# Pair node blocks from block 1 onward: one single-block output group instead of three, with the early schedule of all engines rearranged

A Trainium2 kernel in raw Bass, reviewed for correctness before it was run.

## The reference

~~~python
import numpy as np
import jax
import jax.numpy as jnp
def _softmax(x, axis=-1):
    return jax.nn.softmax(x, axis=axis)
def _gelu(x):
    return jax.nn.gelu(x, approximate=True)
def _silu(x):
    return jax.nn.silu(x)
def _sigmoid(x):
    return jax.nn.sigmoid(x)
def _layernorm(x, axis=-1, eps=1e-05):
    m = jnp.mean(x, axis=axis, keepdims=True)
    v = jnp.var(x, axis=axis, keepdims=True)
    return (x - m) / jnp.sqrt(v + eps)
def _scatter_add(tgt, idx, src, axis=0):
    return tgt.at[idx].add(src)
def _segment_sum(src, seg, n):
    return jax.ops.segment_sum(src, seg, n)
kernel_name = 'mk_gnn_preln_d1_gnn_r8_a14c38'
def setup_inputs(seed: int=0):
    np.random.seed(seed)
    _w = jnp.asarray
    def _rec_inputs():
        import jax
        import jax.numpy as jnp
        _gk = jax.random.key(seed)
        x = -0.000202 + 1 * jax.random.normal(jax.random.fold_in(_gk, 1), (6250, 128), jnp.float32)
        _s = jax.random.randint(jax.random.fold_in(_gk, 2), (50000,), 0, 6250, jnp.int32)
        _d = jax.random.randint(jax.random.fold_in(_gk, 3), (50000,), 0, 6250, jnp.int32)
        _loop = jnp.arange(6250, dtype=jnp.int32)
        src = jnp.concatenate([_s, _d, _loop])
        dst = jnp.concatenate([_d, _s, _loop])
        _o = jnp.argsort(dst, stable=True)
        src = src[_o]
        dst = dst[_o]
        edge_attr_128 = -8.16379e-05 + 0.999858 * jax.random.normal(jax.random.fold_in(_gk, 12), (106250, 128), jnp.float32)
        return (x, src, dst, edge_attr_128)
    x, src, dst, edge_attr_128 = _rec_inputs()
    def _L0_gnn_setup():
        import jax, jax.numpy as jnp
        import numpy as np
        N_NODES = 6250
        N_EDGES = 100000
        F_X = 128
        F_E = 128
        HIDDEN = 512
        F_OUT = 128
        key = jax.random.key(seed)
        k1, k2, k3, k4, k5, k6 = jax.random.split(key, 6)
        nodes = jax.random.normal(k1, (N_NODES, F_X), dtype=jnp.float32)
        edge_attr = jax.random.normal(k2, (N_EDGES, F_E), dtype=jnp.float32)
        senders = jax.random.randint(k3, (N_EDGES,), 0, N_NODES, dtype=jnp.int32)
        receivers = jax.random.randint(k4, (N_EDGES,), 0, N_NODES, dtype=jnp.int32)
        W1 = jax.random.normal(k5, (F_E + F_X, HIDDEN), dtype=jnp.float32) * (1.0 / np.sqrt(F_E + F_X))
        b1 = jnp.zeros((HIDDEN,), dtype=jnp.float32)
        W2 = jax.random.normal(k6, (HIDDEN, F_OUT), dtype=jnp.float32) * (1.0 / np.sqrt(HIDDEN))
        b2 = jnp.zeros((F_OUT,), dtype=jnp.float32)
        return {'nodes': nodes, 'edge_attr': edge_attr, 'senders': senders, 'receivers': receivers, 'W1': W1, 'b1': b1, 'W2': W2, 'b2': b2}
    _L0_gnn_all = _L0_gnn_setup()
    _L0_gnn_in = {k: v for k, v in _L0_gnn_all.items() if k in ('W1', 'b1', 'W2', 'b2')}
    del _L0_gnn_all
    return {'x': x, 'src': src, 'dst': dst, 'edge_attr_128': edge_attr_128, 'L0_gnn_W1': _L0_gnn_in['W1'], 'L0_gnn_b1': _L0_gnn_in['b1'], 'L0_gnn_W2': _L0_gnn_in['W2'], 'L0_gnn_b2': _L0_gnn_in['b2']}
def reference(x, src, dst, edge_attr_128, L0_gnn_W1, L0_gnn_b1, L0_gnn_W2, L0_gnn_b2):
    import jax
    import jax.numpy as jnp
    def _L0_gnn_ref(nodes, edge_attr, senders, receivers, W1, b1, W2, b2):
        import jax, jax.numpy as jnp
        import numpy as np
        N_NODES = 6250
        N_EDGES = 100000
        F_X = 128
        F_E = 128
        HIDDEN = 512
        F_OUT = 128
        agg = jax.ops.segment_sum(edge_attr, receivers, num_segments=N_NODES)
        x = jnp.concatenate([agg, nodes], axis=1)
        h = jax.nn.relu(x @ W1 + b1)
        return h @ W2 + b2
    h = jnp.maximum(_layernorm(x, axis=-1), 0.0)
    x = x + _L0_gnn_ref(h, edge_attr_128, src, dst, L0_gnn_W1, L0_gnn_b1, L0_gnn_W2, L0_gnn_b2)
    return x
_drawn_inputs = setup_inputs
def setup_inputs(seed=0):
    import zlib
    import numpy as np
    out = dict(_drawn_inputs(seed))
    spreads = {'L0_gnn_b1': (0.0, 0.1), 'L0_gnn_b2': (0.0, 0.1)}
    factors = {}
    for name, (base, spread) in spreads.items():
        noise = np.random.default_rng([zlib.crc32(name.encode()), seed]).standard_normal(out[name].shape)
        drawn = base * np.exp(spread * noise) if base else spread * noise
        out[name] = jnp.asarray(drawn.astype(out[name].dtype))
    for name, factor in factors.items():
        out[name] = (out[name] * factor).astype(out[name].dtype)
    return out
~~~

## The kernel before

This version passed the check below.

Parts that the change does not touch are left out, as marked.

~~~python
from contextlib import ExitStack
import concourse.bass as bass
from concourse import mybir
P = 128
F32 = mybir.dt.float32
F32R = mybir.dt.float32r
I32 = mybir.dt.int32
ALU = mybir.AluOpType
ACT = mybir.ActivationFunctionType
AX_X = mybir.AxisListType.X
G = 3
CHUNK = P * G
W = 32
TILES = 4
ROUND = TILES * CHUNK
RING = 8
HOTS = 8
BLOCK = 2 * P
SLACK = 3 * CHUNK
WIDE = 512
CLEARS = 8
def graph_layer(nc, x, dst, edge_attr, W1, b1, W2, b2, out):
    N, F = x.shape
    E = edge_attr.shape[0]
    H = W1.shape[1]
    HT = H // P
    MEAN = E // N
    FULL = E // CHUNK
    REST = E - FULL * CHUNK
    GR = 7
    KREST = REST // GR
    NR = FULL // TILES
    NROUNDS = NR + 1
    NB = -(-N // BLOCK)
    NLAST = N - (NB - 1) * BLOCK
    NWIDE = -(-(N + W) // WIDE)
    CC = FULL - 2 * P
    assert F == P and H == HT * P and HT == 4 and E == MEAN * N
    assert FULL % TILES == 0 and REST == KREST * GR and 0 < KREST <= P and 0 < CC <= P
    assert NLAST % 2 == 0 and NB % 2 == 1
    def rounds_by(b):
        if b >= NB - 1:
            return NROUNDS
        need = MEAN * BLOCK * (b + 1) + SLACK
        return min(-(-need // ROUND), NR)
    for b in range(NB - 1):
        assert ROUND * rounds_by(b) - SLACK >= MEAN * BLOCK * (b + 1) or rounds_by(b) == NROUNDS
    ROUNDS = [list(range(rounds_by(b - 1) if b else 0, rounds_by(b))) for b in range(NB)]
    assert max(len(r) for r in ROUNDS) <= 4
    def chunks_of(r):
        return [FULL] if r == NR else list(range(r * TILES, (r + 1) * TILES))
    def chunks_by(b):
        return min(rounds_by(b) * TILES, FULL) + (rounds_by(b) == NROUNDS)
    def width(b):
        return NLAST // 2 if isinstance(b, int) and b == NB - 1 else P
    ONES = 3
    NS = (NB + ONES) // 2
    assert (NB - ONES) % 2 == 0
    def blocks_of(s):
        if isinstance(s, int) and s < ONES:
            return [s]
        return [s * 2 - ONES, s * 2 - ONES + 1]
    def start_of(s):
        return s * BLOCK if isinstance(s, int) and s < ONES else s * (2 * BLOCK) - ONES * BLOCK
    def group_of(b):
        return b if b < ONES else (b + ONES) // 2
    def group1(k):
        b = k - 1
        return group_of(b) if b >= 0 and blocks_of(group_of(b))[-1] == b else None
    def group2(k):
        return group1(k - 1)
    EARLY = ONES
    FLAG = 19
    assert group1(FLAG) is not None and group2(FLAG) is None
    def cols_of(s):
        return sum(2 * width(b) for b in blocks_of(s))
    def alone(s):
        return isinstance(s, int) and s < ONES
    def place(b):
        first = BLOCK if b >= ONES and (b - ONES) % 2 else 0
        return slice(first, first + 2 * width(b))
    with ExitStack() as ctx:
        def sb(name, shape, dt=F32):
            return ctx.enter_context(nc.sbuf_tensor(name, shape, dt))
        def sem(name):
            return ctx.enter_context(nc.semaphore(name))
# ... lines 87 to 113 left out
        agg_lo = sb("agg_lo", [P, 2 * BLOCK], F32R)
        w2 = sb("w2", [P, HT, F])
        b1_row = sb("b1_row", [HT, P])
        b1_col = sb("b1_col", [P, HT])
        b2_all = sb("b2_all", [P, F])
        negmean = sb("negmean", [P, 2, 2])
# ... lines 120 to 125 left out
        xn = sb("xn", [P, 2, 2, F])
        hidden = sb("hidden", [P, HT, 2 * BLOCK])
        outrow = sb("outrow", [P, 2, 2 * F])
        early = hidden[:, :, :].rearrange("p t n -> p (t n)").bitcast(I32)
# ... lines 130 to 141 left out
        bank = [ctx.enter_context(nc.psum_tensor(f"bank{i}", [P, 512], F32)) for i in range(8)]
# ... lines 143 to 150 left out
        misc_ps = bank[5][:, 384:512]
        b1_ps = hid_ps[3][:, 0:HT]
        b2_ps = hid_ps[3][:, P:2 * P]
        def rows_of(s):
            if alone(s):
                return outrow[:, s % 2:s % 2 + 1, :]
            return outrow_2 if isinstance(s, int) and (s - ONES) % 2 == 0 else outrow[:, :, :]
        def hidden_of(s, t):
            if alone(s):
# ... lines 160 to 196 left out
        residual_ready = sem("residual_ready")
        b1_ready = sem("b1_ready")
        ones_ready = sem("ones_ready")
        b2_spread = sem("b2_spread")
        b2_ready = sem("b2_ready")
        w1_hi_ready = sem("w1_hi_ready")
        w1_ready = sem("w1_ready")
# ... lines 204 to 208 left out
        hidden_summed = sem("hidden_summed")
        hidden_ready = sem("hidden_ready")
        out_summed = sem("out_summed")
        out_added = sem("out_added")
        last_summed = sem("last_summed")
        last_added = sem("last_added")
        over_read = sem("over_read")
        stored_one = [sem(f"stored_one{i}") for i in range(2)]
        stored_pair = [sem(f"stored_pair{i}") for i in range(2)]
        stored_last = sem("stored_last")
# ... lines 219 to 237 left out
        def _(sp):
            def load(r):
                if r >= RING:
                    sp.wait_ge(round_summed, r - RING + 1)
                slot = r % RING
                if r == NR:
                    sp.dma_start(edges[0:KREST, slot, 0:GR * F], rest_v).then_inc(edges_landed[slot], 16)
                else:
                    sp.dma_start(edges[:, slot, :].rearrange("p (t n) -> p t n", t=TILES),
                                 rounds_v[:, r, :, :]).then_inc(edges_landed[slot], 16)
            def load_x(b):
                if b - 3 >= 4:
                    sp.wait_ge(x_landed[b % 4], 16 * ((b - 3) // 4))
                sp.dma_start(xs[:, b, :], x_v[:, b, :]).then_inc(x_landed[b % 4], 16)
            def load_w1(half):
                sp.dma_start(w1[:, half, :], W1[half * P:(half + 1) * P, :]).then_inc(w1_landed[half], 16)
            def store(n, s):
                sp.wait_ge(out_added, n + 1)
                bs, rows = blocks_of(s), rows_of(s)
                first_pass = isinstance(n, int) and n < NS
                if isinstance(s, int) and s == NS - 1:
                    done = stored_last if first_pass else stored
                    sp.dma_start(out_v[:, bs[0], :], rows[:, 0, :]).then_inc(done, 16)
                    sp.wait_ge(last_added, 1 if first_pass else 2)
                    sp.dma_start(out_last_v, rows[0:width(NB - 1), 1, :]).then_inc(done, 16)
                elif len(bs) == 1:
                    done = stored_one[s % 2] if first_pass else stored
                    sp.dma_start(out_v[:, s, :], rows[:, 0, :]).then_inc(done, 16)
                else:
                    done = stored_pair[(s - ONES) % 2] if first_pass else stored
                    sp.dma_start(out_v[:, bass.ds(bs[0], 2), :], rows).then_inc(done, 16)
            sp.dma_start(dstA[:, :], dst[0:P * CHUNK].rearrange("(c e) -> c e", e=CHUNK)).then_inc(dst_landed[0], 16)
            load(0)
            load_w1(1)
            sp.dma_start(xs[:, 1:3, :], x_v[:, 1:3, :]).then_inc(x_next_landed, 16)
            for r in range(1, 4):
                load(r)
            load_w1(0)
            load(4)
            load(5)
            load_x(3)
            load(6)
            sp.dma_start(w2[:, :, :], W2.rearrange("(t p) f -> p t f", p=P)).then_inc(w2_landed, 16)
            load(7)
            for k in range(NB):
                if k + 4 < NB - 1:
                    load_x(k + 4)
                if k + 4 == NB - 1:
                    sp.dma_start(xs[0:NLAST // 2, NB - 1, :], x_last_v).then_inc(x_last_landed, 16)
                early = k <= EARLY + 1
                if early and group2(k - 1) is not None:
                    store(group2(k - 1), group2(k - 1))
                for r in ROUNDS[k]:
                    if r + RING < NROUNDS:
                        load(r + RING)
                if not early and group2(k - 1) is not None:
                    store(group2(k - 1), group2(k - 1))
            store(NS - 2, NS - 2)
            sp.wait_ge(flag_ready, 1)
            again = sp.value_load(flag[0:1, 0:1], min_val=0, max_val=1)
            store(NS - 1, NS - 1)
            for i in range(2):
                sp.wait_ge(stored_one[i], 16 * ((ONES + 1 - i) // 2))
                sp.wait_ge(stored_pair[i], 16 * ((NS - 1 - ONES + 1 - i) // 2))
            sp.wait_ge(stored_last, 32)
            with sp.If(again > 0):
                with sp.Fori(0, FULL) as c:
                    sp.wait_ge(wide_summed, c * NWIDE + 1)
                    sp.dma_start(edges[:, 0:1, 0:G * F], chunks_v[:, bass.ds(c, 1), :]).then_inc(wide_landed, 16)
                sp.wait_ge(wide_summed, FULL * NWIDE + 1)
                sp.dma_start(edges[0:KREST, 0, 0:GR * F], rest_v).then_inc(wide_landed, 16)
                for s in range(ONES):
                    store(NS + s, s)
                with sp.Fori(ONES, NS - 1) as s:
                    store(NS + s, s)
                store(2 * NS - 1, NS - 1)
                sp.wait_ge(stored, 16 * (NS + 1))
        @block.gpsimd
        def _(pool):
            def spread(b):
                w, par = width(b), b % 2
                pool.wait_ge(stats_ready, b + 1)
                if b >= 2:
                    pool.wait_ge(xn_ready, b - 1)
                nc.gpsimd.tensor_scalar(var[0:w, par, :], meanvar[0:w, par, :, 1], 1e-5, None,
                                        ALU.add).then_inc(var_ready, 1)
                nc.gpsimd.tensor_scalar(negmean[0:w, par, :], meanvar[0:w, par, :, 0], -1.0, None,
                                        ALU.mult).then_inc(var_ready, 1)
                pool.wait_ge(var_ready, 2 * b + 2)
# ... lines 327 to 341 left out
            n = NWIDE * WIDE // CLEARS
            def clear(first, last):
                for i in range(first, last):
                    nc.gpsimd.memset(aggT[:, i * n:(i + 1) * n], 0.0).then_inc(agg_cleared, 1)
            clear(0, 2)
# ... lines 347 to 353 left out
        def _(act):
# ... lines 355 to 382 left out
            def round_agg(b, added, halves, n):
                act.wait_ge(agg_added, added)
                if not (isinstance(n, int) and n == 0):
                    act.wait_ge(hidden_summed, n * HT)
                nc.scalar.activation(agg_hi[:, halves].rearrange("f (j p) -> f j p", j=2),
                                     aggT[:, bass.ds(b * BLOCK, halves.stop - halves.start)
                                          ].rearrange("f (p j) -> f j p", j=2), ACT.Copy).then_inc(agg_hi_ready, 1)
            def relu(n, s):
                cols = cols_of(s)
                for t in range(HT):
                    act.wait_ge(hidden_summed, n * HT + t + 1)
                    if t == 0 and not (isinstance(n, int) and n == 0):
                        act.wait_ge(out_summed, n)
                    nc.scalar.activation(hidden[:, t, 0:cols], hidden_of(s, t), ACT.Relu,
                                         bias=b1_col[:, t:t + 1]).then_inc(hidden_ready, 1)
            def round_w1(half):
                act.wait_ge(w1_landed[half], 16)
# ... lines 400 to 407 left out
            act.wait_ge(b2_spread, 1)
            nc.scalar.activation(b1_col[:, :], b1_ps, ACT.Copy).then_inc(b1_ready, 1)
            nc.scalar.activation(b2_all[:, :], b2_ps, ACT.Copy).then_inc(b2_ready, 1)
            copy_sums(0)
            round_w1(0)
            normalise(2)
            act.wait_ge(b1_ready, 1)
            for k in range(1, NB):
                early = k <= EARLY
                if k >= 3:
                    h_out(k)
                if not early:
                    copy_sums(k)
                round_agg(k - 1, chunks_by(k - 1), place(k - 1), group_of(k - 1))
                if group1(k) is not None:
                    relu(group1(k), group1(k))
                if k == 1:
# ... lines 425 to 433 left out
            with act.If(again > 0):
                act.wait_ge(wide_added, FULL * NWIDE + NWIDE + 1)
                def again_group(n, s):
                    if not (isinstance(n, int) and n == NS):
                        act.wait_ge(stored, 16 * (n - NS))
                    for i, b in enumerate(blocks_of(s)):
                        round_agg(b, FULL + 1, slice(i * BLOCK, i * BLOCK + 2 * width(b)), n)
                    relu(n, s)
                for s in range(ONES):
                    again_group(NS + s, s)
                with act.Fori(ONES, NS - 1) as s:
                    again_group(NS + s, s)
                again_group(2 * NS - 1, NS - 1)
        @block.vector
        def _(dve):
# ... lines 449 to 466 left out
            def stats(b):
                w, par = width(b), b % 2
                if b == 0:
                    dve.wait_ge(x_first_landed, 16)
                elif b < 3:
                    dve.wait_ge(x_next_landed, 16)
                elif b == NB - 1:
                    dve.wait_ge(x_last_landed, 16)
                else:
# ... lines 476 to 484 left out
            def add_b2(b):
                w = width(b)
                dve.wait_ge(xn_ready, b + 1)
                if b == 0:
                    dve.wait_ge(b2_ready, 1)
                r = xs[0:w, b, :].rearrange("p (j f) -> p j f", j=2)
                nc.vector.tensor_tensor(r, r, b2_all[0:w, :].unsqueeze(1).to_broadcast([w, 2, F]),
                                        ALU.add).then_inc(residual_ready, 1)
            def rest_of_h(b):
                w = width(b)
                dve.wait_ge(hT_hi_ready, b + 1)
                cols = slice(b * BLOCK, b * BLOCK + 2 * w)
                nc.vector.tensor_tensor(hT_lo[:, cols], tr_ps[:, 0:2 * w], hT_hi[:, cols].bitcast(F32),
                                        ALU.subtract).then_inc(hT_lo_ready, 1)
            def rest_of_agg(n, b, halves):
                dve.wait_ge(agg_hi_ready, n + 1)
                split = lambda t: t.rearrange("f (j p) -> f j p", j=2)
                nc.vector.tensor_tensor(split(agg_lo[:, halves]),
                                        aggT[:, bass.ds(b * BLOCK, halves.stop - halves.start)
                                             ].rearrange("f (p j) -> f j p", j=2),
                                        split(agg_hi[:, halves].bitcast(F32)), ALU.subtract).then_inc(agg_lo_ready, 1)
            def finish(n, s):
                bs = blocks_of(s)
                dve.wait_ge(out_summed, n + 1)
                if isinstance(n, int):
                    dve.wait_ge(residual_ready, min(bs[-1] + 1, NB))
                    if len(bs) == 1 and 2 <= n < ONES:
                        dve.wait_ge(stored_one[n % 2], 16 * (n // 2))
                    if n == ONES + 1:
                        dve.wait_ge(stored_one[0], 16 * ((ONES + 1) // 2))
                        dve.wait_ge(stored_one[1], 16 * (ONES // 2))
                    if ONES + 2 <= n < NS:
                        dve.wait_ge(stored_pair[(n - ONES) % 2], 16 * ((n - ONES) // 2))
                rows = rows_of(s)
                if isinstance(s, int) and s == NS - 1:
                    w = width(bs[1])
                    nc.vector.tensor_tensor(rows[:, 0, :], out_ps[:, 0:2 * F], xs[:, bs[0], :],
                                            ALU.add).then_inc(out_added, 1)
                    dve.wait_ge(last_summed, 1 if n < NS else 2)
                    nc.vector.tensor_tensor(rows[0:w, 1, :], last_ps[0:w, 0:2 * F], xs[0:w, bs[1], :],
                                            ALU.add).then_inc(last_added, 1)
                    return
                if len(bs) == 1:
                    ins = nc.vector.tensor_tensor(rows[:, 0, :], out_ps[:, 0:2 * F], xs[:, s, :], ALU.add)
                else:
                    ins = nc.vector.tensor_tensor(rows, out_ps[:, :].rearrange("p (b f) -> p b f", b=2),
                                                  xs[:, bass.ds(bs[0], 2), :], ALU.add)
                ins.then_inc(out_added, 1)
            def load_bases(k):
                first, last = (chunks_by(k - 1) if k else 0), chunks_by(k)
                _, bases = nc.values_load_multi_w_load_instructions(
                    base_tab[0:1, first:last], engines=[dve.engine], min_val=0, max_val=N - 1,
                    skip_runtime_bounds_check_because="clamped when written")
                return bases
            def add_sums(k, bases):
                first, last = (chunks_by(k - 1) if k else 0), chunks_by(k)
                dve.wait_ge(sums_turned, k + 1)
                if k:
                    dve.wait_ge(agg_added, first)
                order = list(range(first, last, 2)) + list(range(first + 1, last, 2))
                for n, c in enumerate(order):
                    if c == first + 1:
                        dve.wait_ge(agg_added, first + n)
                    win = aggT[:, bass.ds(bases[c - first], W)]
                    at = (c - first) * W
                    nc.vector.tensor_tensor(win, turn_ps[:, at:at + W], win, ALU.add).then_inc(agg_added, 1)
            def relative(i, d, col, rel):
                dve.wait_ge(dst_landed[i], 16)
                link(nc.vector.tensor_copy(col[:, 0:1], d[:, 0:1]))
                nc.vector.tensor_scalar(rel[:, :], d[:, :], col[:, 0:1], None, ALU.subtract).then_inc(rel_ready, 1)
            def turned_ab(i, done, first=0, last=P):
                nc.vector.tensor_copy(
                    relT[:, i * P + first:i * P + last, :].rearrange("p c g -> p g c"),
                    rel_ps[i][:, 0:G * P].rearrange("p (g c) -> p g c", c=P)[:, :, first:last]).then_inc(done, 1)
            def turned_cd(done):
                nc.vector.tensor_copy(relT[:, 2 * P:FULL, :].rearrange("p c g -> p g c"),
# ... lines 561 to 570 left out
            def overrun_limit(col, lim):
                if lim is None:
                    link(nc.vector.tensor_scalar(col[:, 3:4], col[:, 0:1], float(-MEAN), float(FULL * CHUNK - SLACK),
                                                 ALU.mult, ALU.add))
# ... lines 575 to 593 left out
                                    ALU.min).then_inc(bases_ready, 1)
            build(2)
            build(3)
            turned_ab(0, rel_copied, 4 * TILES, P)
            relative(2, dstC, colC, relC)
            relative(3, dstD, colD, relD)
            rest_of_h(1)
            dve.wait_ge(rel_turned, 2)
            turned_ab(1, rel_copied)
            stats(2)
            dve.wait_ge(rel_copied, 2)
            build(4)
            dve.wait_ge(bases_ready, 1)
            bases = load_bases(0)
            for k in range(1, NB):
                if k == 1:
                    dve.wait_ge(agg_cleared, CLEARS)
                add_sums(k - 1, bases)
                if k == 1:
                    rest_of_w1(0)
                if k >= 3:
                    rest_of_h(k)
                rest_of_agg(k - 1, k - 1, place(k - 1))
                if 2 <= k <= EARLY:
                    finish(group2(k), group2(k))
                if k == 1:
                    build(5)
                    build(6)
                    dve.wait_ge(rel_turned, 3)
                    dve.wait_ge(bases_turned, 2)
                    turned_cd(rel_copied)
                    nc.vector.tensor_scalar(base_tab[:, P:FULL], row_ps[0:1, P:FULL], 0.0, float(N - 1), ALU.max,
                                            ALU.min).then_inc(bases_ready, 1)
                    nc.vector.tensor_scalar(base_tab[:, FULL:FULL + 1], colD[:, 0:1], 0.0, float(N - 1), ALU.max,
                                            ALU.min).then_inc(bases_ready, 1)
                    dve.wait_ge(rel_copied, 5)
                    build(7)
                    build(8)
                elif k == 2:
                    build(9)
                if 2 <= k < NB - 1:
                    for r in ROUNDS[k + 1]:
                        build(r)
                if k + 2 < NB:
                    stats(k + 2)
                add_b2(k - 1)
                if k == 6:
# ... lines 641 to 658 left out
                if k == 15:
                    overrun_top(colD, relD)
                    overrun_low(colD, relD)
                if k == 16:
                    overrun_limit(colD, None)
                if k == 17:
                    apart = w1[0:1, 0, 0:FULL - 1]
                    link(nc.vector.tensor_tensor(apart, base_tab[:, 2:FULL + 1], base_tab[:, 0:FULL - 1],
                                                 ALU.subtract))
                    link(nc.vector.tensor_reduce(over[:, 2:3], apart, AX_X, ALU.min))
                    link(nc.vector.tensor_scalar(over[:, 2:3], over[:, 2:3], -1.0, float(W), ALU.mult, ALU.add))
                if k == FLAG:
                    dve.wait_ge(overrun_turned, 1)
                    nc.vector.tensor_reduce(over[:, 0:1], row_ps[0:1, 0:FULL], AX_X, ALU.max).then_inc(over_read, 1)
                    dve.wait_ge(overrun_ready, 4)
                    link(nc.vector.tensor_copy(over[:, 1:2], colD[:, 5:6]))
                    dve.wait_ge(over_read, 1)
                    link(nc.vector.tensor_reduce(colD[:, 6:7], over[:, :], AX_X, ALU.max))
                    nc.vector.tensor_scalar(flag[:, :], colD[:, 6:7], 0.0, None, ALU.is_gt).then_inc(flag_ready, 1)
                if k == 1:
                    rest_of_h(2)
                    dve.wait_ge(bases_ready, 3)
                bases = load_bases(k)
                if k > EARLY and group2(k) is not None:
                    finish(group2(k), group2(k))
            add_sums(NB - 1, bases)
            rest_of_agg(NB - 1, NB - 1, place(NB - 1))
            add_b2(NB - 1)
            finish(NS - 1, NS - 1)
            dve.wait_ge(flag_ready, 1)
            again = dve.value_load(flag[0:1, 0:1], min_val=0, max_val=1)
            with dve.If(again > 0):
                dve.wait_ge(round_summed, NROUNDS)
                for col, rel in ((colA, relA), (colB, relB), (colC, relC), (colD, relD)):
                    nc.vector.tensor_scalar(rel[:, :], rel[:, :], col[:, 0:1], None, ALU.add).then_inc(wide_rel_ready, 1)
                for j in range(NWIDE):
                    nc.vector.memset(wide_base[:, j:j + 1], float(j * WIDE)).then_inc(wide_rel_ready, 1)
                dve.wait_ge(agg_hi_ready, NB)
                nc.vector.memset(aggT[:, :], 0.0).then_inc(wide_added, 1)
                dve.wait_ge(wide_turned, 1)
                turned_ab(0, wide_copied)
                turned_ab(1, wide_copied)
                turned_cd(wide_copied)
                dve.wait_ge(wide_copied, 4)
                dve.wait_ge(wide_rel_ready, 4 + NWIDE)
                def wide(c, of, p, g):
                    with dve.Fori(0, NWIDE) as j:
                        n = c * NWIDE + j
                        dve.wait_ge(wide_added, n + 1)
                        nc.vector.tensor_scalar(wide_dst[0:p, 0:g], of, wide_base[0:p, bass.ds(j, 1)], None,
                                                ALU.subtract).then_inc(wide_dst_ready, 1)
                        dve.wait_ge(wide_dst_ready, n + 1)
# ... lines 711 to 721 left out
                def again_group(n, s):
                    for i, b in enumerate(blocks_of(s)):
                        rest_of_agg(NB + b, b, slice(i * BLOCK, i * BLOCK + 2 * width(b)))
                    finish(n, s)
                for s in range(ONES):
                    again_group(NS + s, s)
                with dve.Fori(ONES, NS - 1) as s:
                    again_group(NS + s, s)
                again_group(2 * NS - 1, NS - 1)
        @block.tensor
        def _(pe):
# ... lines 733 to 744 left out
            def turn_columns_bc(i):
                nc.tensor.transpose(row_ps[0:1, P:2 * P], colB[:, i:i + 1], ident[:, :])
                return nc.tensor.transpose(row_ps[0:1, 2 * P:FULL], colC[:, i:i + 1], ident[0:CC, 0:CC])
            def sum_rounds(k, first=0, last=4):
                if k >= 1 and first == 0:
                    pe.wait_ge(sums_copied, k)
                for i, r in list(enumerate(ROUNDS[k]))[first:last]:
                    slot, hots = r % RING, r % HOTS
                    cols = slice(i * F, (i + 1) * F)
# ... lines 754 to 762 left out
                            for t in range(TILES):
                                e = t * G + g
                                ins = nc.tensor.matmul(sums_ps[t * W:(t + 1) * W, cols], onehot[:, hots, e, :],
                                                       edges[:, slot, e * F:(e + 1) * F], start=(g == 0),
                                                       stop=(g == G - 1))
                    ins.then_inc(round_summed, 1)
            def turn_sums(k):
                pe.wait_ge(sums_copied, k + 1)
                if k >= 1:
                    pe.wait_ge(agg_added, chunks_by(k - 1))
                rows = W if k == NB - 1 else P
                for i in range(len(ROUNDS[k])):
                    ins = nc.tensor.transpose(turn_ps[:, i * F:i * F + rows], sums[0:rows, k % 2, i * F:(i + 1) * F],
                                              ident[0:rows, 0:rows])
                ins.then_inc(sums_turned, 1)
            def turn_x(b):
                w, par = width(b), b % 2
                pe.wait_ge(xn_ready, b + 1)
                if b >= 1:
                    pe.wait_ge(hT_lo_ready, b)
                for j in range(2):
                    ins = nc.tensor.transpose(tr_ps[:, j * w:(j + 1) * w], xn[0:w, par, j, :], ident[0:w, 0:w])
                ins.then_inc(h_turned, 1)
            def layer1_h(n, s, first=0, last=HT):
                here = bass.ds(start_of(s), cols_of(s))
                if isinstance(n, int) and n == 2:
                    pe.wait_ge(hidden_ready, HT)
                elif not isinstance(n, int) or n > 2:
                    pe.wait_ge(hidden_ready, n * HT)
                if isinstance(n, int) and n < NS:
                    pe.wait_ge(hT_lo_ready, blocks_of(s)[-1] + 1)
                for t in range(first, last):
                    to = slice(t * P, (t + 1) * P)
                    opens = t % 2 == 0 or not alone(s)
                    products = ((w1_hi, hT_hi), (w1_hi, hT_lo), (w1_lo, hT_hi))
                    for i, (wt, v) in enumerate(products):
                        nc.tensor.matmul(hidden_of(s, t), wt[:, 1, to], v[:, here], start=(opens and i == 0), stop=False)
            def layer1_agg(n, s, done):
                cols = cols_of(s)
                pe.wait_ge(agg_lo_ready, done)
                for t in range(HT):
                    to = slice(t * P, (t + 1) * P)
                    closes = t % 2 == 1 or not alone(s)
                    products = ((w1_hi, agg_hi), (w1_hi, agg_lo), (w1_lo, agg_hi))
                    for i, (wt, v) in enumerate(products):
                        ins = nc.tensor.matmul(hidden_of(s, t), wt[:, 0, to], v[:, 0:cols], start=False,
                                               stop=(closes and i == 2))
                    if closes:
                        ins.then_inc(hidden_summed, 2 if alone(s) else 1)
            def layer2(n, s):
                if not (isinstance(n, int) and n == 0):
                    pe.wait_ge(out_added, n)
                ends = isinstance(s, int) and s == NS - 1
                at = 0
                for i, b in enumerate(blocks_of(s)):
                    w = width(b)
                    o = last_ps if ends and i else out_ps[:, 2 * i * F:2 * (i + 1) * F]
                    if ends and i and n >= NS:
                        pe.wait_ge(last_added, 1)
                    for j in range(2):
                        for t in range(HT):
                            if i == 0 and j == 0:
                                pe.wait_ge(hidden_ready, n * HT + t + 1)
                            ins = nc.tensor.matmul(o[0:w, j * F:(j + 1) * F], hidden[:, t, at:at + w], w2[:, t, :],
                                                   start=(t == 0), stop=(t == HT - 1))
                        at += w
                    if ends and i == 0:
# ... lines 830 to 839 left out
            idle(3, hid_ps[3])
            sum_rounds(0, 0, 1)
            pe.wait_ge(rel_ready, 2)
            turn_ab(1, relB).then_inc(rel_turned, 1)
            idle(2, hid_ps[3])
            turn_x(0)
            idle(8, hid_ps[3])
            sum_rounds(0, 1, 2)
            pe.wait_ge(w1_ready, 1)
            layer1_h(0, 0)
            turn_x(1)
            sum_rounds(0, 2, 3)
            pe.wait_ge(b1_landed, 16)
            pe.wait_ge(bases_ready, 1)
            nc.tensor.transpose(b1_ps, b1_row[:, :], ident[0:HT, 0:HT])
            pe.wait_ge(b2_landed, 16)
            pe.wait_ge(ones_ready, 1)
            nc.tensor.matmul(b2_ps, ones, b2_row, start=True, stop=True).then_inc(b2_spread, 1)
            pe.wait_ge(rel_ready, 4)
            turn_cd().then_inc(rel_turned, 1)
            turn_columns_bc(0).then_inc(bases_turned, 1)
            sum_rounds(0, 3, 4)
            pe.wait_ge(rel_copied, 2)
            layer1_h(1, 1, 0, 2)
            pe.wait_ge(rel_copied, 3)
            turn_sums(0)
            pe.wait_ge(b1_ready, 1)
            pe.wait_ge(b2_ready, 1)
            layer1_h(1, 1, 2, 4)
            for k in range(1, NB):
                one, two = group1(k), group2(k)
                if k == 2:
                    pe.wait_ge(w2_landed, 16)
                    pe.wait_ge(rel_copied, 5)
                    pe.wait_ge(bases_ready, 2)
                if k == FLAG + 1:
                    pe.wait_ge(over_read, 1)
                if k == 1:
                    sum_rounds(1, 0, 1)
                    idle(6, tr_ps)
                    pe.wait_ge(w1_ready, 2)
                    layer1_agg(0, 0, 1)
                    sum_rounds(1, 1, 2)
                    turn_x(2)
                    sum_rounds(1, 2, 4)
                    layer1_h(2, 2)
                    turn_sums(1)
                elif k <= EARLY:
                    layer2(two, two)
                    sum_rounds(k, 0, 2)
                    layer1_agg(one, one, blocks_of(one)[-1] + 1)
                    sum_rounds(k, 2, 4)
                    turn_x(k + 1)
                    turn_sums(k)
                else:
                    sum_rounds(k)
                    if two is not None:
                        layer2(two, two)
                    if one is not None:
                        layer1_h(one, one)
                    turn_sums(k)
                    if k + 1 < NB:
                        turn_x(k + 1)
                    if one is not None:
                        layer1_agg(one, one, blocks_of(one)[-1] + 1)
                if k == FLAG:
                    pe.wait_ge(overrun_ready, 4)
                    pe.wait_ge(out_added, group1(FLAG))
                    turn_column_a(5)
                    turn_columns_bc(5).then_inc(overrun_turned, 1)
            layer1_h(NS - 1, NS - 1)
            layer1_agg(NS - 1, NS - 1, NB)
            layer2(NS - 1, NS - 1)
            pe.wait_ge(flag_ready, 1)
            again = pe.value_load(flag[0:1, 0:1], min_val=0, max_val=1)
            with pe.If(again > 0):
                pe.wait_ge(wide_rel_ready, 4)
# ... lines 917 to 935 left out
                def again_group(n, s):
                    layer1_h(n, s)
                    layer1_agg(n, s, NB + blocks_of(s)[-1] + 1)
                    layer2(n, s)
                for s in range(ONES):
                    again_group(NS + s, s)
                with pe.Fori(ONES, NS - 1) as s:
                    again_group(NS + s, s)
                again_group(2 * NS - 1, NS - 1)
_INS = ["x", "dst", "edge_attr_128", "L0_gnn_W1", "L0_gnn_b1", "L0_gnn_W2", "L0_gnn_b2"]
def kernel(**inputs):
# ... lines 947 to 952 left out
    for name in _INS:
        a = _np.ascontiguousarray(inputs[name])
        arrays[f"in_{name}"] = a
        args.append(nc.dram_tensor(f"in_{name}", a.shape, _mybir.dt.from_np(a.dtype), kind="ExternalInput").ap())
    out = nc.dram_tensor("out_rows", inputs["x"].shape, F32, kind="ExternalOutput").ap()
# ... lines 958 to 961 left out
~~~

## The change

The change reduces the single-block groups from three to one by setting `ONES = 1`. Blocks 1 and 2 then form a pair like all later blocks, which saves matmul, activation and store instructions. Group 1's layer 1 no longer starts before the loop. Its `h` half moves to trip 2 of the tensor engine and its aggregate half to trip 3, and the store waits, `finish` conditions and `layer1_h` wait are adapted to the new numbering.

~~~diff
--- before.py
+++ after.py
@@ -52,9 +52,9 @@
     def chunks_by(b):
         return min(rounds_by(b) * TILES, FULL) + (rounds_by(b) == NROUNDS)
     def width(b):
         return NLAST // 2 if isinstance(b, int) and b == NB - 1 else P
-    ONES = 3
+    ONES = 1
     NS = (NB + ONES) // 2
     assert (NB - ONES) % 2 == 0
     def blocks_of(s):
         if isinstance(s, int) and s < ONES:
@@ -296,10 +296,10 @@
             sp.wait_ge(flag_ready, 1)
             again = sp.value_load(flag[0:1, 0:1], min_val=0, max_val=1)
             store(NS - 1, NS - 1)
             for i in range(2):
-                sp.wait_ge(stored_one[i], 16 * ((ONES + 1 - i) // 2))
                 sp.wait_ge(stored_pair[i], 16 * ((NS - 1 - ONES + 1 - i) // 2))
+            sp.wait_ge(stored_one[0], 16)
             sp.wait_ge(stored_last, 32)
             with sp.If(again > 0):
                 with sp.Fori(0, FULL) as c:
                     sp.wait_ge(wide_summed, c * NWIDE + 1)
@@ -511,9 +511,8 @@
                     if len(bs) == 1 and 2 <= n < ONES:
                         dve.wait_ge(stored_one[n % 2], 16 * (n // 2))
                     if n == ONES + 1:
                         dve.wait_ge(stored_one[0], 16 * ((ONES + 1) // 2))
-                        dve.wait_ge(stored_one[1], 16 * (ONES // 2))
                     if ONES + 2 <= n < NS:
                         dve.wait_ge(stored_pair[(n - ONES) % 2], 16 * ((n - ONES) // 2))
                 rows = rows_of(s)
                 if isinstance(s, int) and s == NS - 1:
@@ -613,9 +612,9 @@
                     rest_of_w1(0)
                 if k >= 3:
                     rest_of_h(k)
                 rest_of_agg(k - 1, k - 1, place(k - 1))
-                if 2 <= k <= EARLY:
+                if k == 2:
                     finish(group2(k), group2(k))
                 if k == 1:
                     build(5)
                     build(6)
@@ -678,9 +677,9 @@
                 if k == 1:
                     rest_of_h(2)
                     dve.wait_ge(bases_ready, 3)
                 bases = load_bases(k)
-                if k > EARLY and group2(k) is not None:
+                if k > 2 and group2(k) is not None:
                     finish(group2(k), group2(k))
             add_sums(NB - 1, bases)
             rest_of_agg(NB - 1, NB - 1, place(NB - 1))
             add_b2(NB - 1)
@@ -782,17 +781,15 @@
                     pe.wait_ge(hT_lo_ready, b)
                 for j in range(2):
                     ins = nc.tensor.transpose(tr_ps[:, j * w:(j + 1) * w], xn[0:w, par, j, :], ident[0:w, 0:w])
                 ins.then_inc(h_turned, 1)
-            def layer1_h(n, s, first=0, last=HT):
+            def layer1_h(n, s):
                 here = bass.ds(start_of(s), cols_of(s))
-                if isinstance(n, int) and n == 2:
-                    pe.wait_ge(hidden_ready, HT)
-                elif not isinstance(n, int) or n > 2:
+                if not isinstance(n, int) or n >= 1:
                     pe.wait_ge(hidden_ready, n * HT)
                 if isinstance(n, int) and n < NS:
                     pe.wait_ge(hT_lo_ready, blocks_of(s)[-1] + 1)
-                for t in range(first, last):
+                for t in range(HT):
                     to = slice(t * P, (t + 1) * P)
                     opens = t % 2 == 0 or not alone(s)
                     products = ((w1_hi, hT_hi), (w1_hi, hT_lo), (w1_lo, hT_hi))
                     for i, (wt, v) in enumerate(products):
@@ -859,14 +856,10 @@
             turn_cd().then_inc(rel_turned, 1)
             turn_columns_bc(0).then_inc(bases_turned, 1)
             sum_rounds(0, 3, 4)
             pe.wait_ge(rel_copied, 2)
-            layer1_h(1, 1, 0, 2)
             pe.wait_ge(rel_copied, 3)
             turn_sums(0)
-            pe.wait_ge(b1_ready, 1)
-            pe.wait_ge(b2_ready, 1)
-            layer1_h(1, 1, 2, 4)
             for k in range(1, NB):
                 one, two = group1(k), group2(k)
                 if k == 2:
                     pe.wait_ge(w2_landed, 16)
@@ -881,17 +874,22 @@
                     layer1_agg(0, 0, 1)
                     sum_rounds(1, 1, 2)
                     turn_x(2)
                     sum_rounds(1, 2, 4)
-                    layer1_h(2, 2)
                     turn_sums(1)
-                elif k <= EARLY:
-                    layer2(two, two)
-                    sum_rounds(k, 0, 2)
-                    layer1_agg(one, one, blocks_of(one)[-1] + 1)
-                    sum_rounds(k, 2, 4)
-                    turn_x(k + 1)
-                    turn_sums(k)
+                elif k == 2:
+                    layer2(0, 0)
+                    sum_rounds(2)
+                    turn_x(3)
+                    pe.wait_ge(b1_ready, 1)
+                    pe.wait_ge(b2_ready, 1)
+                    layer1_h(1, 1)
+                    turn_sums(2)
+                elif k == 3:
+                    sum_rounds(3)
+                    turn_x(4)
+                    layer1_agg(1, 1, 3)
+                    turn_sums(3)
                 else:
                     sum_rounds(k)
                     if two is not None:
                         layer2(two, two)
~~~

## The check

The check is the build for the chip, then a run in the instruction-level simulator with its race detector on. The run must end, and the outputs must be finite and agree with the reference within bounds. The ways it can end:

A. it passes
B. a data race: two accesses to the same memory (SBUF, PSUM or DRAM) that nothing orders, a PSUM bank conflict among them
C. a semaphore race: a wait that different increments can meet, or an increment or clear that is not ordered with a wait and can change what the wait sees
D. deadlock or hang: instructions wait on each other for ever, whether the build finds the cycle, the simulator stops, or the run times out
E. NaN or inf turns up in an output or on the way
F. wrong values: finite, but they differ from the reference by more than the check allows
G. a read of memory that was never written or still holds another tile's data, or an access out of bounds
H. the build refuses the kernel: no space, an operand or instruction that the hardware rules do not allow, or a check of the builder such as low-precision accumulation
I. the chip stops the program with an error

## The review, before the run

**Constants.** With E = 106250 and N = 6250: MEAN = 17, FULL = 276, NROUNDS = 70 and NB = 25. With `ONES = 1`, NS = 13 and EARLY = 1. Groups are [0], [1,2], …, [23,24]. `group1(k)` is set for odd k, `group2(k)` for even k from 2. The FLAG asserts hold: `group1(19)` is 9 and `group2(19)` is None.

**Checked and found safe**
- Stores: pair groups 1..11 give six increments on `stored_pair[0]` and five on `stored_pair[1]`. The final wait `(NS - 1 - ONES + 1 - i) // 2` asks for 6 and 5. `stored_one[0]` gets 16 from group 0.
- Output rows: group 2 reuses `outrow` after `stored_one[0]` reaches 16. Groups 3 and up wait on the pair two groups earlier.
- Group coverage: `finish` runs for 0 at k=2, 1 at k=4, …, 11 at k=24, then 12 after the loop. `layer2` covers the same groups. `turn_x` still covers 0..24 once each.
- Hidden PSUM: group 1 fills all four `hid_ps` banks. `layer1_h(1, 1)` waits `hidden_ready` 4, `b1_ready` and `b2_ready`, so group 0's sums and both bias rows have been read.
- `agg_hi`/`agg_lo`: `round_agg(1)` waits `hidden_summed` 4, so `layer1_agg(0)` has finished reading.
- `hidden`: `relu(1)` waits `out_summed` 1.
- The rerun path under `again` uses the same formulas with `Fori(1, 12)`, and its counts agree.
- Numerics are the same products in the same order per output column.

**Least trusted: ACT's `early = k <= EARLY`, which the diff leaves alone.** EARLY falls from 3 to 1, so at k=2 ACT now takes the branch `if not early: copy_sums(k)` before `round_agg(k - 1, ...)`. Previously trips 1 to 3 did not take this branch, so `copy_sums` came later there.

Rounds per block are ceil((4352(b+1) + 1152) / 1536).
- b=1: 9856/1536 = 6.42, so 7.
- b=2: 14208/1536 = 9.25, so 10.

ROUNDS[2] is therefore [7, 8, 9].

One-hots on DVE: before the loop the builds reach round 4. Trip 1 does `build(5)` to `build(8)`. Round 9 comes from `elif k == 2: build(9)`. That line stands after `rest_of_agg(k - 1, k - 1, place(k - 1))` in the same trip.

Trip 2 on each engine:
- ACT: `copy_sums(2)`, then `round_agg(1)`. The body of `copy_sums` is left out. It must need rounds 7, 8 and 9 summed (`round_summed` 10), because `turn_sums(2)` transposes all three copied slices.
- PE: `layer2(0, 0)`, then `sum_rounds(2)`. Round 9 needs the one-hot of `build(9)`.
- DVE: `add_sums(1)`, then `rest_of_agg(1, ...)` with `dve.wait_ge(agg_hi_ready, n + 1)`, which is 2. Only then come `finish(0)` and `build(9)`.

`agg_hi_ready` is incremented only by `round_agg`, and `round_agg(0)` brings it to 1. The second increment is `round_agg(1)`, which sits behind `copy_sums(2)` in ACT's in-order stream.

This closes a cycle. ACT waits for round 9 from PE. PE waits for `build(9)` from DVE. DVE waits for `round_agg(1)` from ACT. No deeper buffer helps, because the missing one-hot has only one producer. The stall has `round_summed` at 9 and `agg_hi_ready` at 1.

The old version escaped because `copy_sums(2)` was not ahead of `round_agg(1)`. From k=4 the order is harmless, because `for r in ROUNDS[k + 1]: build(r)` builds each block's rounds one trip ahead. At k=3 it is also harmless, since rounds 10 to 12 are built at k=2. Only k=2 has a round built inside its own trip.

Nothing before this point in the changed code looks like an earlier race. The removed tensor work only frees banks, and the `rel_copied` waits remain.

Chances: A 4%, B 2%, C 1%, D 90%, E 0.5%, F 1%, G 0.5%, H 1%, I 0%.

Forecast: D

## The result

The version deadlocked.

~~~text
DeadlockException: Deadlock detected!
simulate(): machine quiescent with 41 timeline(s) still parked — deadlock:
  core 0 I-1355: parked on SemWait { wait: SyncWait { sync_type: semaphore, id: 156, ant_name: Some("agg_hi_ready"), wait_mode: sem_ge_imm, wait_value: Some(2), wait_reg: None }, receive_overhead_ns: 7 }
  core 0 I-1357: parked on DeviceAcquire { device: Engine { engine: DVE, component: WAIT_STAGE }, role: OTHER, parts: DeviceParts { mask: 65535, mode: 0 } }
  core 0 I-371: parked on SemWait { wait: SyncWait { sync_type: semaphore, id: 144, ant_name: Some("stats_ready"), wait_mode: sem_ge_imm, wait_value: Some(5), wait_reg: None }, receive_overhead_ns: 8 }
  core 0 I-4125: parked on DeviceAcquire { device: Engine { engine: PE, component: WAIT_STAGE }, role: OTHER, parts: DeviceParts { mask: 65535, mode: 0 } }
  core 0 I-4125: parked on SemWait { wait: SyncWait { sync_type: semaphore, id: 138, ant_name: Some("onehot_ready"), wait_mode: sem_ge_imm, wait_value: Some(10), wait_reg: None }, receive_overhead_ns: 29 }
  core 0 I-4126: parked on DeviceAcquire { device: Engine { engine: PE, component: WAIT_STAGE }, role: OTHER, parts: DeviceParts { mask: 65535, mode: 0 } }
  core 0 I-4127: parked on DeviceAcquire { device: Engine { engine: PE, component: WAIT_STAGE }, role: OTHER, parts: DeviceParts { mask: 65535, mode: 0 } }
  core 0 I-4128: parked on DeviceAcquire { device: Engine { engine: PE, component: WAIT_STAGE }, role: OTHER, parts: DeviceParts { mask: 65535, mode: 0 } }
  core 0 I-4129: parked on DeviceAcquire { device: Engine { engine: PE, component: WAIT_STAGE }, role: OTHER, parts: DeviceParts { mask: 65535, mode: 0 } }
  core 0 I-4130: parked on DeviceAcquire { device: Engine { engine: PE, component: WAIT_STAGE }, role: OTHER, parts: DeviceParts { mask: 65535, mode: 0 } }
  core 0 I-4131: parked on DeviceAcquire { device: Engine { engine: PE, component: WAIT_STAGE }, role: OTHER, parts: DeviceParts { mask: 65535, mode: 0 } }
  core 0 I-4132: parked on DeviceAcquire { device: Engine { engine: PE, component: WAIT_STAGE }, role: OTHER, parts: DeviceParts { mask: 65535, mode: 0 } }
  core 0 I-4133: parked on DeviceAcquire { device: Engine { engine: PE, component: ISSUE_QUEUE }, role: OTHER, parts: DeviceParts { mask: 65535, mode: 0 } }
  core 0 I-591: parked on SemWait { wait: SyncWait { sync_type: semaphore, id: 139, ant_name: Some("round_summed"), wait_mode: sem_ge_imm, wait_value: Some(10), wait_reg: None }, receive_overhead_ns: 4 }
[cut]
~~~

## The repair

A later version passed the same check. Against the failing version:

~~~diff
--- before.py
+++ after.py
@@ -622,19 +622,18 @@
                     dve.wait_ge(bases_turned, 2)
                     turned_cd(rel_copied)
                     nc.vector.tensor_scalar(base_tab[:, P:FULL], row_ps[0:1, P:FULL], 0.0, float(N - 1), ALU.max,
                                             ALU.min).then_inc(bases_ready, 1)
                     nc.vector.tensor_scalar(base_tab[:, FULL:FULL + 1], colD[:, 0:1], 0.0, float(N - 1), ALU.max,
                                             ALU.min).then_inc(bases_ready, 1)
                     dve.wait_ge(rel_copied, 5)
                     build(7)
                     build(8)
-                elif k == 2:
                     build(9)
                 if 2 <= k < NB - 1:
                     for r in ROUNDS[k + 1]:
                         build(r)
                 if k + 2 < NB:
                     stats(k + 2)
                 add_b2(k - 1)
                 if k == 6:
                     overrun_top(colA, relA)
~~~

## Why

The fault is a cycle of three waits on trip k=2 of the loops on ACT, DVE and PE. Lowering `ONES` from 3 to 1 created it through a name that the diff does not touch on ACT.

`EARLY = ONES`, so EARLY falls from 3 to 1. ACT computes `early = k <= EARLY`. At k=2 this was true and is now false, so ACT runs `if not early: copy_sums(k)` before `round_agg(k - 1, ...)`. In the old version that line was skipped on trips 1 to 3. The place where those trips copied their sums is in lines left out.

The rounds follow from `rounds_by`. With MEAN = 17, block 1 ends at ceil(9856/1536) = 7 rounds and block 2 at ceil(14208/1536) = 10. So `ROUNDS[2]` is 7, 8 and 9. Rounds 5 to 8 are built on DVE's trip 1, but round 9 is built by `elif k == 2: build(9)`, in its own trip.

Each waiter and holder on trip 2, in code order:

- DVE has `add_sums(1)`, then `rest_of_agg(1, 1, ...)` with `dve.wait_ge(agg_hi_ready, n + 1)`, which is 2, then `finish(0, 0)`, then `build(9)`.
- ACT has `copy_sums(2)`, then `round_agg(1, ...)`, which makes the second increment of `agg_hi_ready`. The first came from `round_agg(0, ...)` on trip 1.
- PE has `layer2(0, 0)`, then `sum_rounds(2)` over rounds 7, 8 and 9.

So DVE waits for ACT's `round_agg(1)`. ACT stands before it in `copy_sums(2)`, waiting for round 9 to be summed. PE cannot sum round 9 without the one-hot of `build(9)`, which stands behind DVE's wait.

The tool prints the three waits of this cycle. I-1355 waits for `agg_hi_ready` to reach 2. I-4125 waits for `onehot_ready` to reach 10, which is the tenth build, round 9. I-591 waits for `round_summed` to reach 10.

The wait for `stats_ready` at 5 is a victim. The fifth `stats` call is `stats(4)`, from `stats(k + 2)` at k=2, which stands after `build(9)` on DVE.

The repair deletes the single line `elif k == 2:`, so `build(9)` joins the `k == 1` branch after `build(8)`. DVE then makes the tenth one-hot before it reaches trip 2's `rest_of_agg`. PE can sum round 9, ACT can finish `copy_sums(2)` and reach `round_agg(1)`, and DVE is released.

With `HOTS = 8`, round 9 takes slot 1 from round 1. PE sums round 1 in the prologue with `sum_rounds(0, 1, 2)`, so the slot is free without the blocked work. The repair is a cure: it removes the edge from PE to DVE's trip 2 and weakens no wait. Every other line in the hunk is unchanged context. ACT's `early` test is also unchanged in the version that passed, so its order alone is not fatal.

Keeping ACT's old order at k=2 might also break the cycle; this is not run.

The evidence does not settle everything. The bodies of `copy_sums` and `build` are left out, and the listing is cut. SP's `load(17)` also waits for `round_summed` at 10. I-591 is placed on ACT by its number, between the Pool wait I-371 and the DVE wait I-1355, which follows the order of the blocks in the code.

## On a chip

It would hang a chip as well: each of the three waits needs an increment that lies behind another of them in an in-order stream, so the execute would run until its timeout. This rests on the code and on the Trainium skill's "Debugging Trainium Hangs", which lists unsatisfiable semaphore waits as a usual cause of kernel hangs; it was not run on a chip.

## The review in hindsight

The review was right in letter and cause. The deciding step was to look for what else depends on the changed constant: it found "ACT's `early = k <= EARLY`, which the diff leaves alone" and saw that k=2 now runs `copy_sums(2)` ahead of `round_agg(1)`.

Counting `ROUNDS[2]` as 7, 8 and 9, and noticing that of these round 9 alone is built inside its own trip, then closed the cycle. Its sentence "Only k=2 has a round built inside its own trip" is too wide: rounds 5 and 6 of `ROUNDS[1]` are built on trip 1, where ACT's `early` is still true. Its predicted values, `round_summed` at 9 and `agg_hi_ready` at 1, agree with the printed waits for 10 and 2.

The need of `copy_sums(2)` for all ten rounds was inferred from `turn_sums(2)`, since the body is left out, and the review said so. It did not list the engines stalled behind the cycle, SP at `load(17)` by the code and Pool at the printed `stats_ready` wait, but neither is part of the cause.

## What to carry to other kernels

When a constant changes, list every name derived from it and re-evaluate each branch on every engine, including lines the diff does not show as changed. For each trip whose order moved, write down the in-order streams side by side and follow each wait to the increment it needs and on to the waits that stand before that increment, and check that no such chain comes back to where it began. Work that is produced in the trip that consumes it, such as a last buffer built just in time, is the first place to look; building it a trip earlier removed the cycle here.
